# A change to a kernel

A Trainium2 kernel in raw Bass. Each change is traced through the code before it is run; then its result is given, and at the end why.

## The inputs

From the reference program:

~~~python
kernel_name = 'mk_dlrm_tower_d1_rec_r8_ab8b57'
~~~

The reference program's inputs, by name, type and shape:

~~~text
dense_ctx: float32 [1024, 16]
ids: int32 [1024, 26]
tbl_0: float32 [1000, 32]
tbl_1: float32 [12500, 32]
tbl_2: float32 [1250, 32]
tbl_3: float32 [1000, 32]
tbl_4: float32 [125000, 32]
tbl_5: float32 [12500, 32]
tbl_6: float32 [12500, 32]
tbl_7: float32 [1000, 32]
tbl_8: float32 [1000, 32]
tbl_9: float32 [1250, 32]
tbl_10: float32 [12500, 32]
tbl_11: float32 [1000, 32]
tbl_12: float32 [1000, 32]
tbl_13: float32 [1250, 32]
tbl_14: float32 [125000, 32]
tbl_15: float32 [12500, 32]
tbl_16: float32 [1250, 32]
tbl_17: float32 [1000, 32]
tbl_18: float32 [1250, 32]
tbl_19: float32 [12500, 32]
tbl_20: float32 [1250, 32]
tbl_21: float32 [125000, 32]
tbl_22: float32 [12500, 32]
tbl_23: float32 [1000, 32]
tbl_24: float32 [1250, 32]
tbl_25: float32 [125000, 32]
W_top1: float32 [272, 512]
b_top1: float32 [512]
W_top2: float32 [512, 256]
b_top2: float32 [256]
W_top3: float32 [256, 1]
L0_rec_W1: float32 [128, 26, 26]
L0_rec_b1: float32 [128]
L0_rec_W2: float32 [128, 128, 26]
L0_rec_b2: float32 [128]
~~~

## The kernel

This version passes the check below.

~~~python
import concourse.bass as bass
from concourse import mybir
from contextlib import ExitStack
F32 = mybir.dt.float32
I32 = mybir.dt.int32
ALU = mybir.AluOpType
ACT = mybir.ActivationFunctionType
BATCH, FIELDS, K, H = 1024, 26, 32, 128
DENSE, TOP1, TOP2 = 16, 512, 256
P = 128
TILES = BATCH // P
Q = P // K
R = P // Q
HALVES, RH = 2, R // 2
MID0, HIGH0 = 9, 15
LAST0 = 4
MIDS, HIGHS = HIGH0 - MID0, FIELDS - HIGH0
GROUPS = (range(HIGH0, FIELDS), range(MID0, HIGH0), range(LAST0, MID0), range(LAST0))
HOT = (0, 3, 8)
HOT0 = 3
HOT_N = (TILES - HOT0) * R
HOT_CHUNKS = 8
GATHERED = [[f for f in fs if f not in HOT] for fs in GROUPS]
assert HOT0 % 2 and all(fs == list(range(fs[0], fs[-1] + 1)) for fs in GATHERED) and len(HOT) <= HOT0
def triangle(n, first=0):
    return sum(n - a for a in range(first, n))
SMALL_PAIRS = 1 + MID0
HIGH_PAIRS = SMALL_PAIRS + triangle(MID0)
RECT = HIGH_PAIRS + triangle(FIELDS, HIGH0)
MID_PAIRS = RECT + HIGH0 * HIGHS
CORNER = MID_PAIRS + triangle(HIGH0, MID0)
US = CORNER + MID0 * MIDS
def small_at(a):
    return SMALL_PAIRS + sum(MID0 - x for x in range(a))
def mid_at(a):
    return MID_PAIRS + sum(HIGH0 - x for x in range(MID0, a))
def high_at(a):
    return HIGH_PAIRS + sum(FIELDS - x for x in range(HIGH0, a))
def rect_at(x, z):
    return RECT + x * HIGHS + z - HIGH0
def corner_at(s, m):
    return CORNER + s * MIDS + m - MID0
TRIANGLES = ([(a, small_at(a), MID0) for a in range(MID0)]
             + [(a, mid_at(a), HIGH0) for a in range(MID0, HIGH0)]
             + [(a, high_at(a), FIELDS) for a in range(HIGH0, FIELDS)])
ROW0 = (0, rect_at(MID0, HIGH0))
ROWS = (RECT, CORNER - ROW0[1])
ALL_ROWS = sum(ROWS)
COLS = (1 + FIELDS, 1 + HIGH0)
UNIT0 = (0, COLS[0])
SUM_UNITS = sum(COLS)
CROSS_UNIT = SUM_UNITS
CROSS_ROWS = MID0 * HIGHS
CORNER_S = (P - ROWS[1]) // MIDS
REST_UNIT = CROSS_UNIT + 1
REST_ROWS = (MID0 - CORNER_S) * MIDS
UNITS = REST_UNIT + 1
ONES_ROWS = ROWS[1] + CORNER_S * MIDS
SPARE = P - ROWS[1]
def first_row(m):
    return (m - MID0) * HIGHS
def packing():
    many = [m for m in range(MID0, HIGH0) if ROWS[1] - first_row(m) >= SPARE]
    packs = [(many[0], len(many), ROWS[1] - SPARE, ROWS[1], 0, 0)]
    rest = []
    for m in range(MID0, HIGH0):
        end = ROWS[1] - SPARE * (m in many)
        while end > first_row(m):
            rest.append((m, max(first_row(m), end - SPARE), end))
            end = rest[-1][1]
    used = [SPARE] * len(many) + [0] * (MID0 - len(many))
    for m, lo, hi in sorted(rest, key=lambda piece: piece[1] - piece[2]):
        host = next(x for x in range(MID0) if used[x] + hi - lo <= SPARE)
        packs.append((m, 1, lo, hi, host, used[host]))
        used[host] += hi - lo
    return packs, used
PACKS, USED = packing()
def z2_rows(unit):
    if unit < UNIT0[1]:
        return ROWS[0]
    x = unit - UNIT0[1] - 1
    return ROWS[1] + USED[x] if x < MID0 else 0
Z2_UNITS = [[u for u in range(UNIT0[c] + 1, UNIT0[c] + COLS[c]) if z2_rows(u)] for c in (0, 1)]
assert CROSS_ROWS + REST_ROWS <= P
PAIRS = FIELDS * FIELDS
BANK = 512
RPB = (4, 8)
LOOPS = TILES // 2 - 1
FILLS = [(c, r) for b in range(R // 8) for c, r in ((0, 8 * b), (0, 8 * b + 4), (1, 8 * b))]
FILLS[-3:] = FILLS[-1:] + FILLS[-3:-1]
PACKED_FILLS = len(FILLS) - 2
TURNS = -(-UNITS // 4)
assert max(ROWS) <= P and TURNS % 3 == 0 == len(FILLS) % 3
assert max(RPB[c] * COLS[c] * Q for c in (0, 1)) <= BANK and US <= BANK
def weights_of(u):
    if u == CROSS_UNIT:
        return None, RECT, CROSS_ROWS
    if u == REST_UNIT:
        return None, US - REST_ROWS, REST_ROWS
    if u == UNIT0[1]:
        return None, ROW0[1], ONES_ROWS
    c = int(u >= UNIT0[1])
    return (None if u in UNIT0 else u - UNIT0[c] - 1), ROW0[c], ROWS[c]
def dlrm_tower(nc, ids, hot_ids, table_row, tables, dense_t, w1, w2_t, vectors, wt1, wt2, out):
    with ExitStack() as ctx:
        def sb(name, shape, dt=F32):
            return ctx.enter_context(nc.sbuf_tensor(name, shape, dt))
        def sem(name):
            return ctx.enter_context(nc.semaphore(name))
        idx = [sb(f"idx{t}", [P, FIELDS], I32) for t in range(2)]
        rows = [sb(f"rows{t}", [P, FIELDS * K]) for t in range(2)]
        feats = sb("feats", [P, FIELDS, R])
        pairs = [sb(f"pairs{h}", [P, RH, ALL_ROWS]) for h in range(HALVES)]
        blocks = [sb(f"blocks{h}", [P, RH, COLS[0], Q]) for h in range(HALVES)]
        sums = sb("sums", [P, SUM_UNITS, P])
        s1 = sb("s1", [P, US])
        u_mem = sb("u_mem", [P, FIELDS, US])
        cross = sb("cross", [CROSS_ROWS + REST_ROWS, P])
        ident = sb("ident", [P, P])
        hot_idx = sb("hot_idx", [P, len(HOT), Q * HOT_N], I32)
        row_sb = sb("row_sb", [P, HOT_CHUNKS])
        hot_tables = [sb(f"hot_table{f}", [tables[f].shape[0] // HOT_CHUNKS, HOT_CHUNKS, K]) for f in HOT]
        one_hot = sb("one_hot", [P, HOT_CHUNKS, Q * HOT_N])
        hot_feats = sb("hot_feats", [P, len(HOT), HOT_N])
        vectors_sb = sb("vectors_sb", [P, 2 + TOP1 // P + 2 * (TOP2 // P)])
        b1_sb, b2_sb = vectors_sb[:, 0:1], vectors_sb[:, 1:2]
        bt1_sb = vectors_sb[:, 2:2 + TOP1 // P]
        bt2_sb = vectors_sb[:, 2 + TOP1 // P:2 + TOP1 // P + TOP2 // P]
        wt3_sb = vectors_sb[:, 2 + TOP1 // P + TOP2 // P:]
        b2k = sb("b2k", [P, 1])
        z_sb = sb("z_sb", [H, 2, P])
        h1_sb = sb("h1_sb", [P, TOP1 // P, P])
        h1_dense = sb("h1_dense", [P, TOP1 // P, BATCH])
        h2_sb = sb("h2_sb", [P, TOP2 // P, P])
        y_sb = sb("y_sb", [1, BATCH])
        wt1_z = sb("wt1_z", [H, 2, TOP1])
        wt1_d = sb("wt1_d", [P, TOP1])
        wt2_sb = sb("wt2_sb", [P, TOP1 // P, TOP2])
        dense_sb = sb("dense_sb", [P, BATCH])
        wr_mem = sb("wr_mem", [P, UNITS * H])
        w2_sb = wr_mem[:, 0:FIELDS * H].rearrange("i (j h) -> i j h", j=FIELDS)
        w1_sb = wr_mem[:, FIELDS * H:FIELDS * H + PAIRS].rearrange("i (a b) -> i a b", a=FIELDS)
        wr = wr_mem[:, :].rearrange("w (u h) -> w u h", h=H)
        banks = ctx.enter_context(nc.psum_tensor("banks", [P, 8, BANK], F32))
        feats_ps = banks[:, 0:2, :].rearrange("p b w -> p (b w)")[:, 0:FIELDS * R].rearrange(
            "p (f r) -> p f r", r=R)
        RING = (2, 3, 4)
        U_RING = (2, 3, 4, 5, 6, 7)
        z_ps = banks[:, 5, 0:2 * P].rearrange("h (l n) -> h l n", l=2)
        h1_ps = banks[:, 6, :].rearrange("h (m n) -> h m n", n=P)
        h2_ps = banks[:, 7, 0:TOP2 // P * P].rearrange("h (m n) -> h m n", n=P)
        y_ps = banks[0:1, 7, 3 * P:4 * P]
        DENSE_BANKS = (5, 6, 7)
        EARLY_DENSE = 3
        def dense_bank(n):
            return DENSE_BANKS[(n - EARLY_DENSE) % len(DENSE_BANKS)]
        HOT_BANKS = (4, 6, 6)
        DENSE_PARTS = [(m, b) for m in range(TOP1 // P) for b in range(BATCH // BANK)]
        Z1_BANK, H1_BANKS, H2_BANKS = 0, (2, 3, 4, 6), (7, 1)
        vectors_loaded = sem("vectors_loaded")
        w1_loaded = sem("w1_loaded")
        w2_loaded = [sem(f"w2_loaded{k}") for k in range(2)]
        dense_loaded = sem("dense_loaded")
        top_loaded = sem("top_loaded")
        ids_loaded = [sem(f"ids_loaded{t}") for t in range(2)]
        gathered = [[sem(f"gathered{t}_{n}") for n in range(len(GROUPS))] for t in range(2)]
        gather_started = sem("gather_started")
        ident_zeroed = sem("ident_zeroed")
        ident_made = sem("ident_made")
        s1_steps = sem("s1_steps")
        u_made = sem("u_made")
        u_kept = sem("u_kept")
        dense_zeroed = sem("dense_zeroed")
        zeroed = sem("zeroed")
        folds = sem("folds")
        hot_ids_loaded = [sem("first_hot_ids_loaded"), sem("more_hot_ids_loaded")]
        hot_tables_loaded = sem("hot_tables_loaded")
        hot_ready = sem("hot_ready")
        hot_made, hot_kept = sem("hot_made"), sem("hot_kept")
        late_gathered = [[sem(f"late_gathered{t}_{n}") for n in range(len(GROUPS))] for t in range(2)]
        feats_made = [sem(f"feats_made{n}") for n in range(len(GROUPS))]
        upper_made, all_made = feats_made[1], feats_made[-1]
        blocks_made = sem("blocks_made")
        pairs_made = sem("pairs_made")
        bank_filled = sem("bank_filled")
        bank_drained = sem("bank_drained")
        weights_moved = sem("weights_moved")
        cross_moved = sem("cross_moved")
        sums_packed = sem("sums_packed")
        dense_made, dense_kept = sem("dense_made"), sem("dense_kept")
        h1_added = sem("h1_added")
        z_made, z_kept = sem("z_made"), sem("z_kept")
        h1_made, h1_kept = sem("h1_made"), sem("h1_kept")
        h2_made, h2_kept = sem("h2_made"), sem("h2_kept")
        y_made, y_kept = sem("y_made"), sem("y_kept")
        last_z1_made, last_z1_kept = sem("last_z1_made"), sem("last_z1_kept")
        last_h1_made = sem("last_h1_made")
        last_h1_kept = [sem(f"last_h1_kept{m}") for m in range(TOP1 // P)]
        last_h2_made = sem("last_h2_made")
        last_h2_kept = [sem(f"last_h2_kept{m}") for m in range(TOP2 // P)]
        out_stored = sem("out_stored")
        LAST = (LOOPS, 1)
        def fill(g, t, k):
            return g * (2 * len(FILLS)) + (TURNS + t * len(FILLS) + k)
        def u(j, pair, *dims):
            return bass.AP(u_mem, j * US + pair, [[FIELDS * US, P], *map(list, dims)])
        block = ctx.enter_context(nc.Block())
        @block.sync
        def _(sp):
            def load_hot_ids(i):
                sp.dma_start(hot_idx[:, i, :], hot_ids[i:i + 1, :].broadcast_to([P, Q * HOT_N])).then_inc(
                    hot_ids_loaded[min(i, 1)], 16)
            sp.dma_start(idx[0][:, :], ids[0:P, :]).then_inc(ids_loaded[0], 16)
            sp.dma_start(vectors_sb[:, :], vectors).then_inc(vectors_loaded, 16)
            sp.dma_start(w1_sb.rearrange("i a b -> i (a b)"), w1).then_inc(w1_loaded, 16)
            sp.wait_ge(dense_zeroed, 2)
            sp.dma_start(wt1_d[0:DENSE, :], wt1[2 * H:2 * H + DENSE, :]).then_inc(dense_loaded, 16)
            sp.dma_start(dense_sb[0:DENSE, :], dense_t).then_inc(dense_loaded, 16)
            for k in range(2):
                if k == 1:
                    sp.dma_start(row_sb[:, :], table_row).then_inc(hot_ids_loaded[0], 16)
                    load_hot_ids(0)
                js = slice(k * FIELDS // 2, (k + 1) * FIELDS // 2)
                sp.dma_start(w2_sb[:, js, :].rearrange("i j h -> i (j h)"),
                             w2_t[:, js.start * H:js.stop * H]).then_inc(w2_loaded[k], 16)
            sp.dma_start(idx[1][:, :], ids[P:2 * P, :]).then_inc(ids_loaded[1], 16)
            sp.dma_start(wt1_z[:, :, :], wt1[0:2 * H, :].rearrange("(l h) n -> h l n", l=2)).then_inc(top_loaded, 16)
            for i in range(1, len(HOT)):
                load_hot_ids(i)
            for i, f in enumerate(HOT):
                sp.dma_start(hot_tables[i][:, :, :],
                             tables[f].rearrange("(p c) k -> p c k", c=HOT_CHUNKS)).then_inc(
                                 hot_tables_loaded, 16)
            sp.dma_start(wt2_sb[:, :, :], wt2.rearrange("(m h) n -> h m n", h=P)).then_inc(top_loaded, 16)
            def load_ids(g, t):
                sp.wait_ge(all_made, g * 2 + (t + 1))
                sp.dma_start(idx[t % 2][:, :],
                             ids[bass.ds(g * (2 * P) + (t + 2) * P, P), :]).then_inc(ids_loaded[t % 2], 16)
            def pack(units, moved):
                first = UNIT0[1] + 1
                for m, n, lo, hi, host, at in PACKS:
                    sp.dma_start(units[ROWS[1] + at:ROWS[1] + at + hi - lo, first + host:first + host + n, :],
                                 units[lo:hi, first + m:first + m + n, :]).then_inc(moved, 16)
            def move_sums(g, t):
                sp.wait_ge(bank_drained, fill(g, t, PACKED_FILLS))
                pack(sums, sums_packed)
                sp.wait_ge(bank_drained, fill(g, t + 1, 0))
                for to, ss, fs in ((sums[ROWS[1]:ONES_ROWS, UNIT0[1], :], range(CORNER_S), range(MID0, HIGH0)),
                                   (cross[0:CROSS_ROWS, :], range(MID0), range(HIGH0, FIELDS)),
                                   (cross[CROSS_ROWS:CROSS_ROWS + REST_ROWS, :], range(CORNER_S, MID0),
                                    range(MID0, HIGH0))):
                    sp.dma_start(to, sums[1 + ss.start:1 + ss.stop, 1 + fs.start:1 + fs.stop, :]).then_inc(
                        cross_moved, 16)
            sp.wait_ge(bank_drained, TURNS)
            pack(wr, weights_moved)
            sp.dma_start(wr[CROSS_ROWS:CROSS_ROWS + REST_ROWS, CROSS_UNIT, :],
                         wr[0:REST_ROWS, REST_UNIT, :]).then_inc(weights_moved, 16)
            sp.wait_ge(all_made, 1)
            sp.dma_start(idx[0][:, :], ids[2 * P:3 * P, :]).then_inc(ids_loaded[0], 16)
            move_sums(0, 0)
            load_ids(0, 1)
            move_sums(0, 1)
            with sp.Fori(1, LOOPS) as g:
                for t in range(2):
                    load_ids(g, t)
                    move_sums(g, t)
            move_sums(LOOPS, 0)
            move_sums(LOOPS, 1)
            sp.wait_ge(y_kept, TILES)
            sp.dma_start(out, y_sb[:, :]).then_inc(out_stored, 16)
            sp.wait_ge(out_stored, 16)
        @block.gpsimd
        def _(pool):
            pool.memset(dense_sb[:, :], 0.0).then_inc(dense_zeroed, 1)
            pool.memset(ident[:, :], 0.0).then_inc(ident_zeroed, 1)
            pool.wait_ge(ident_zeroed, 1)
            pool.affine_select(out=ident[:, :], in_=ident[:, :], compare_op=ALU.not_equal, fill=1.0,
                               base=0, pattern=[[-1, P]], channel_multiplier=1).then_inc(ident_made, 1)
            def gather(g, t, late=False):
                pool.wait_ge(ids_loaded[t % 2], (g + (t // 2 + 1)) * 16)
                pool.sem_inc(gather_started, 1)
                for n, fs in enumerate(GROUPS):
                    done = (late_gathered if late else gathered)[t % 2][n]
                    for f in GATHERED[n] if late else fs:
                        pool.indirect_dma_start(
                            rows[t % 2][:, f * K:(f + 1) * K], None, tables[f],
                            bass.IndirectOffsetOnAxis(ap=idx[t % 2][:, f:f + 1], axis=0),
                        ).then_inc(done, 16)
            for t in range(HOT0):
                gather(0, t)
            with pool.Fori(HOT0 // 2, LOOPS) as g:
                for t in (1, 2):
                    gather(g, t, late=True)
            gather(*LAST, late=True)
        @block.vector
        def _(dve):
            dve.memset(wt1_d[:, :], 0.0).then_inc(dense_zeroed, 1)
            dve.memset(s1[:, 1:SMALL_PAIRS], 0.0)
            dve.wait_ge(w1_loaded, 16)
            diagonal = w1_sb.rearrange("i a b -> i (a b)")[:, 0:PAIRS:FIELDS + 1]
            dve.tensor_scalar(diagonal, diagonal, 0.5, None, ALU.mult).then_inc(s1_steps, 1)
            dve.wait_ge(vectors_loaded, 16)
            dve.tensor_copy(s1[:, 0:1], b1_sb)
            dve.tensor_scalar(b2k[:, :], b2_sb, float(K), None, ALU.mult)
            w1_ba = w1_sb.rearrange("i a b -> i b a")
            def both_orders(place, a, b):
                n = (a.stop - a.start) * (b.stop - b.start)
                return dve.tensor_tensor(
                    s1[:, place:place + n].rearrange("i (a b) -> i a b", b=b.stop - b.start),
                    w1_sb[:, a, b], w1_ba[:, a, b], ALU.add)
            both_orders(CORNER, slice(0, MID0), slice(MID0, HIGH0))
            both_orders(RECT, slice(0, HIGH0), slice(HIGH0, FIELDS))
            dve.wait_ge(s1_steps, 1)
            for a, place, end in TRIANGLES:
                last = both_orders(place, slice(a, a + 1), slice(a, end))
            last.then_inc(s1_steps, 1)
            for h in range(HALVES):
                last = dve.memset(blocks[h][:, :, :, :].rearrange("p r c q -> p (r c q)"), 0.0)
            last.then_inc(zeroed, 1)
            dve.wait_ge(zeroed, 1)
            for h in range(HALVES):
                for q in range(Q):
                    dve.memset(blocks[h][q * K:(q + 1) * K, :, 0, q], 1.0)
                dve.memset(pairs[h][:, :, 0], 1.0)
            def add(to, part):
                return dve.tensor_tensor(to, to, part, ALU.add)
            def make_one_hot(i):
                if i == 0:
                    dve.wait_ge(hot_ids_loaded[0], 16 * 2)
                if i == 1:
                    dve.wait_ge(hot_ids_loaded[1], 16 * (len(HOT) - 1))
                if i:
                    dve.wait_ge(hot_made, i)
                size = tables[HOT[i]].shape[0] // HOT_CHUNKS
                for c in range(HOT_CHUNKS):
                    last = dve.tensor_scalar(one_hot[0:size, c, :], hot_idx[0:size, i, :], row_sb[0:size, c:c + 1],
                                             None, ALU.is_equal)
                last.then_inc(hot_ready, 1)
            def transpose(g, t, n, late=False):
                if late:
                    fs = slice(GATHERED[n][0], GATHERED[n][-1] + 1)
                    dve.wait_ge(late_gathered[t % 2][n], g * (16 * len(GATHERED[n])))
                else:
                    fs = slice(GROUPS[n].start, GROUPS[n].stop)
                    dve.wait_ge(gathered[t % 2][n], (g + (t // 2 + 1)) * (16 * len(GROUPS[n])))
                fk = slice(fs.start * K, fs.stop * K)
                dve.transpose(feats[:, fs, :].rearrange("p f r -> p (f r)"), rows[t % 2][:, fk])
                dve.transpose(feats_ps[:, fs, :].rearrange("p f r -> p (f r)"),
                              rows[t % 2][:, fk]).then_inc(feats_made[n], 1)
            def products(h, a, end, row):
                rs = slice(h * RH, (h + 1) * RH)
                bs = slice(HIGH0 if end == FIELDS and a < HIGH0 else a, end)
                n = bs.stop - bs.start
                return dve.tensor_tensor(
                    pairs[h][:, :, row:row + n].rearrange("p r w -> p w r"), feats_ps[:, bs, rs],
                    feats[:, a:a + 1, rs].broadcast_to([P, n, RH]), ALU.mult)
            def make_rows(h, n, columns=True):
                fs = GROUPS[n]
                if n == 1:
                    for m in fs:
                        products(h, m, FIELDS, ROWS[0] + (m - MID0) * HIGHS)
                if n >= 2:
                    rs = slice(h * RH, (h + 1) * RH)
                    for q in range(Q) if columns else ():
                        part = slice(q * K, (q + 1) * K)
                        dve.tensor_copy(blocks[h][part, :, 1 + fs.start:1 + fs.stop, q].rearrange("p r f -> p f r"),
                                        feats_ps[part, fs.start:fs.stop, rs])
                    dve.tensor_copy(pairs[h][:, :, 1 + fs.start:1 + fs.stop].rearrange("p r w -> p w r"),
                                    feats_ps[:, fs.start:fs.stop, rs])
                for a, place, end in TRIANGLES[fs.start:fs.stop]:
                    last = products(h, a, end, place if place < ROWS[0] else place - ROW0[1] + ROWS[0])
                return last
            def tile(g, t, late=False):
                dve.wait_ge(pairs_made, g * (2 * HALVES) + HALVES * t)
                dve.wait_ge(blocks_made, g * (2 * HALVES) + HALVES * t)
                if late:
                    for i, f in enumerate(HOT):
                        hot = hot_feats[:, i, bass.ds(g * (2 * R) + (t - HOT0) * R, R)]
                        dve.tensor_copy(feats[:, f, :], hot)
                        dve.tensor_copy(feats_ps[:, f, :], hot)
                def rows_of(n):
                    transpose(g, t, n, late)
                    dve.wait_ge(feats_made[n], g * 2 + (t + 1))
                def half_free(h):
                    dve.wait_ge(bank_filled, fill(g, t - 1, (h + 1) * len(FILLS) // HALVES))
                rows_of(0)
                half_free(0)
                make_rows(0, 0)
                rows_of(1)
                make_rows(0, 1)
                half_free(1)
                make_rows(1, 0)
                rows_of(2)
                make_rows(0, 2)
                rows_of(3)
                make_rows(0, 3).then_inc(pairs_made, 1)
                for n in (1, 2, 3):
                    last = make_rows(1, n)
                last.then_inc(pairs_made, 1)
            def add_dense(g, t):
                dve.wait_ge(h1_made, g * 2 + (t + 1))
                dve.tensor_tensor(h1_sb[:, :, :], h1_ps, h1_dense[:, :, bass.ds(g * (2 * P) + t * P, P)],
                                  ALU.add).then_inc(h1_added, 1)
            make_one_hot(0)
            S, M, Z = MID0, MIDS, HIGHS
            HALF_HIGH = HIGH0 + HIGHS // 2
            for a in range(MID0, HIGH0):
                dve.wait_ge(u_kept, a + 1)
                add(u(0, rect_at(a, HIGH0), (US, S), (1, Z)), u(a, rect_at(0, HIGH0), (Z, S), (1, Z)))
                last = add(u(0, mid_at(a), (US, S), (1, HIGH0 - a)), u(a, corner_at(0, a), (M, S), (1, HIGH0 - a)))
                if a > MID0:
                    add(u(MID0, rect_at(a, HIGH0), (US, a - MID0), (1, Z)),
                        u(a, rect_at(MID0, HIGH0), (Z, a - MID0), (1, Z)))
            for a in range(MID0):
                last = add(u(MID0, small_at(a), (US, M), (1, S - a)), u(a, corner_at(a, MID0), (1, M), (US, S - a)))
            last.then_inc(folds, 1)
            dve.wait_ge(folds, 1)
            for a in range(MID0, HIGH0 - 1):
                add(u(0, mid_at(a) + 1, (US, S), (1, HIGH0 - a - 1)), u(a + 1, corner_at(0, a), (M, S), (US, HIGH0 - a - 1)))
            for a in range(MID0 - 1):
                add(u(MID0, small_at(a) + 1, (US, M), (1, S - a - 1)), u(a, corner_at(a + 1, MID0), (1, M), (M, S - a - 1)))
            def first_of_small(zs):
                for a in range(MID0):
                    add(u(zs.start, small_at(a), (US, len(zs)), (1, S - a)),
                        u(a, rect_at(a, zs.start), (1, len(zs)), (US, S - a)))
            for a in range(HIGH0, FIELDS):
                dve.wait_ge(u_kept, a + 1)
                add(u(0, high_at(a), (US, HIGH0), (1, FIELDS - a)), u(a, rect_at(0, a), (Z, HIGH0), (1, FIELDS - a)))
                add(u(0, rect_at(MID0, a), (US, S), (Z, M)), u(a, corner_at(0, MID0), (M, S), (1, M)))
                if a == HALF_HIGH:
                    first_of_small(range(HIGH0, HALF_HIGH + 1))
                if a == FIELDS - 4:
                    transpose(0, 0, 0)
                if a == FIELDS - 2:
                    transpose(0, 0, 1)
            first_of_small(range(HALF_HIGH + 1, FIELDS))
            for a in range(MID0, HIGH0):
                last = add(u(a, rect_at(a, HIGH0), (Z, HIGH0 - a), (1, Z)), u(HIGH0, mid_at(a), (1, HIGH0 - a), (US, Z)))
            last.then_inc(folds, 1)
            dve.wait_ge(folds, 2)
            for a in range(HIGH0, FIELDS - 1):
                add(u(0, high_at(a) + 1, (US, HIGH0), (1, FIELDS - a - 1)), u(a + 1, rect_at(0, a), (Z, HIGH0), (US, FIELDS - a - 1)))
            for a in range(MID0 - 1):
                last = add(u(HIGH0, small_at(a) + 1, (US, Z), (1, S - a - 1)), u(a, rect_at(a + 1, HIGH0), (1, Z), (Z, S - a - 1)))
            last.then_inc(folds, 1)
            for n in range(2, len(GROUPS)):
                transpose(0, 0, n)
            for h in range(HALVES):
                for n in range(len(GROUPS)):
                    dve.wait_ge(feats_made[n], 1)
                    last = make_rows(h, n, columns=False)
                last.then_inc(pairs_made, 1)
            dve.wait_ge(dense_kept, BATCH // BANK * (TOP1 // P))
            for t in range(1, HOT0):
                if t < len(HOT):
                    make_one_hot(t)
                tile(0, t)
                add_dense(0, t - 1)
            dve.wait_ge(hot_kept, len(HOT))
            with dve.Fori(HOT0 // 2, LOOPS) as g:
                for t in (1, 2):
                    tile(g, t, late=True)
                    add_dense(g, t - 1)
            tile(*LAST, late=True)
            add_dense(LOOPS, 0)
            for m in range(1, TOP1 // P, 2):
                dve.wait_ge(last_h1_made, m + 1)
                dve.tensor_scalar(h1_sb[:, m, :], banks[:, H1_BANKS[m], 0:P], bt1_sb[:, m:m + 1], 0.0,
                                  ALU.add, ALU.max).then_inc(last_h1_kept[m], 1)
            dve.wait_ge(last_h2_made, 2)
            dve.tensor_scalar(h2_sb[:, 1, :], banks[:, H2_BANKS[1], 0:P], bt2_sb[:, 1:2], 0.0,
                              ALU.add, ALU.max).then_inc(last_h2_kept[1], 1)
        @block.tensor
        def _(pe):
            def dense_part(n):
                m, b = DENSE_PARTS[n]
                pe.matmul(banks[:, dense_bank(n), :], wt1_d[:, m * P:(m + 1) * P],
                          dense_sb[:, b * BANK:(b + 1) * BANK], start=True, stop=True).then_inc(dense_made, 1)
            pe.wait_ge(dense_loaded, 16 * 2)
            for n in range(EARLY_DENSE):
                dense_part(n)
            pe.wait_ge(s1_steps, 2)
            for j in range(FIELDS):
                if j % (FIELDS // 2) == 0:
                    pe.wait_ge(w2_loaded[j // (FIELDS // 2)], 16)
                if j >= len(U_RING):
                    pe.wait_ge(u_kept, j + 1 - len(U_RING))
                elif U_RING[j] in [dense_bank(n) for n in range(EARLY_DENSE)]:
                    pe.wait_ge(dense_kept, EARLY_DENSE)
                pe.matmul(banks[:, U_RING[j % len(U_RING)], 0:US], w2_sb[:, j, :], s1[:, :],
                          start=True, stop=True).then_inc(u_made, 1)
            def sums_fill(g, t, k):
                c, r0 = FILLS[k]
                if k % (len(FILLS) // HALVES) == 0:
                    pe.wait_ge(blocks_made, g * 4 + (2 * t + r0 // RH + 1))
                    pe.wait_ge(pairs_made, g * 4 + (2 * t + r0 // RH + 1))
                pe.wait_ge(bank_drained, fill(g, t, k - 2))
                width = COLS[c] * Q
                for r in range(r0, r0 + RPB[c]):
                    h, at_row = r // RH, c * ROWS[0]
                    last = pe.matmul(banks[0:ROWS[c], RING[k % 3], (r - r0) * width:(r - r0 + 1) * width],
                                     pairs[h][:, r % RH, at_row:at_row + ROWS[c]],
                                     blocks[h][:, r % RH, 0:COLS[c], :].rearrange("p c q -> p (c q)"),
                                     start=True, stop=True)
                last.then_inc(bank_filled, 1)
            def z2(units):
                for unit in units:
                    n = z2_rows(unit)
                    last = pe.matmul(z_ps[:, 1, :], wr[0:n, unit, :], sums[0:n, unit, :],
                                     start=(unit == Z2_UNITS[0][0]), stop=(unit == Z2_UNITS[1][-1]))
                return last
            def z1(z1_ps):
                pe.matmul(z1_ps, wr[0:ROWS[0], UNIT0[0], :], sums[0:ROWS[0], UNIT0[0], :], start=True, stop=False)
                pe.matmul(z1_ps, wr[0:ONES_ROWS, UNIT0[1], :], sums[0:ONES_ROWS, UNIT0[1], :],
                          start=False, stop=False)
                n = CROSS_ROWS + REST_ROWS
                return pe.matmul(z1_ps, wr[0:n, CROSS_UNIT, :], cross[:, :], start=False, stop=True)
            def z(g, t):
                pe.wait_ge(bank_drained, fill(g, t + 1, 0))
                z2(Z2_UNITS[0])
                pe.wait_ge(sums_packed, (g * 2 + (t + 1)) * (16 * len(PACKS)))
                z2(Z2_UNITS[1])
            def z_rest(g, t):
                pe.wait_ge(cross_moved, (g * 2 + (t + 1)) * (16 * 3))
                z1(z_ps[:, 0, :]).then_inc(z_made, 1)
            def hidden1(g, t):
                pe.wait_ge(z_kept, g * 2 + (t + 1))
                for m in range(TOP1 // P):
                    ms = slice(m * P, (m + 1) * P)
                    pe.matmul(h1_ps[:, m, :], wt1_z[:, 0, ms], z_sb[:, 0, :], start=True, stop=False)
                    last = pe.matmul(h1_ps[:, m, :], wt1_z[:, 1, ms], z_sb[:, 1, :], start=False, stop=True)
                last.then_inc(h1_made, 1)
            def hidden2(g, t):
                pe.wait_ge(h1_kept, g * 2 + (t + 1))
                for m in range(TOP2 // P):
                    for c in range(TOP1 // P):
                        last = pe.matmul(h2_ps[:, m, :], wt2_sb[:, c, m * P:(m + 1) * P], h1_sb[:, c, :],
                                         start=(c == 0), stop=(c == TOP1 // P - 1))
                last.then_inc(h2_made, 1)
            def output(g, t):
                pe.wait_ge(h2_kept, g * 2 + (t + 1))
                for c in range(TOP2 // P):
                    last = pe.matmul(y_ps, wt3_sb[:, c:c + 1], h2_sb[:, c, :],
                                     start=(c == 0), stop=(c == TOP2 // P - 1))
                last.then_inc(y_made, 1)
            def tile(g, t):
                for k in range(len(FILLS)):
                    sums_fill(g, t, k)
                    if k == 2:
                        hidden1(g, t - 1)
                hidden2(g, t - 1)
                z(g, t)
                output(g, t - 1)
                z_rest(g, t)
            def hot(i):
                pe.wait_ge(hot_tables_loaded, 16 * len(HOT))
                pe.wait_ge(hot_ready, i + 1)
                size = tables[HOT[i]].shape[0] // HOT_CHUNKS
                for c in range(HOT_CHUNKS):
                    for q in range(Q):
                        last = pe.matmul(banks[q * K:(q + 1) * K, HOT_BANKS[i], 0:HOT_N], hot_tables[i][:, c, :],
                                         one_hot[0:size, c, q * HOT_N:(q + 1) * HOT_N],
                                         start=(c == 0), stop=(c == HOT_CHUNKS - 1))
                last.then_inc(hot_made, 1)
            for n in range(EARLY_DENSE, len(DENSE_PARTS) - 1):
                if n - EARLY_DENSE >= len(DENSE_BANKS):
                    pe.wait_ge(dense_kept, n + 1 - len(DENSE_BANKS))
                else:
                    pe.wait_ge(u_kept, 1 + max(j for j in range(FIELDS)
                                               if U_RING[j % len(U_RING)] == dense_bank(n)))
                dense_part(n)
            pe.wait_ge(u_kept, FIELDS)
            hot(0)
            pe.wait_ge(ident_made, 1)
            pe.wait_ge(folds, 3)
            for k in range(TURNS):
                if RING[k % 3] == HOT_BANKS[0] and k < 3:
                    pe.wait_ge(hot_kept, 1)
                if k >= 3:
                    pe.wait_ge(bank_drained, k - 2)
                for unit in range(4 * k, min(4 * k + 4, UNITS)):
                    j, pair, n = weights_of(unit)
                    weights = s1[:, pair:pair + n] if j is None else u_mem[:, j, pair:pair + n]
                    last = pe.transpose(banks[0:n, RING[k % 3], (unit % 4) * H:(unit % 4 + 1) * H],
                                        weights, ident[:, :])
                last.then_inc(bank_filled, 1)
            for k in range(len(FILLS)):
                sums_fill(0, 0, k)
            pe.wait_ge(dense_kept, len(DENSE_PARTS) - 1)
            dense_part(len(DENSE_PARTS) - 1)
            pe.wait_ge(weights_moved, 16 * (len(PACKS) + 1))
            z(0, 0)
            z_rest(0, 0)
            pe.wait_ge(top_loaded, 16 * 2)
            for t in range(1, HOT0):
                if t < len(HOT):
                    hot(t)
                tile(0, t)
            with pe.Fori(HOT0 // 2, LOOPS) as g:
                for t in (1, 2):
                    tile(g, t)
            g, t = LAST
            for k in range(len(FILLS)):
                sums_fill(g, t, k)
                if k == 1:
                    hidden1(g, t - 1)
                elif k == 7:
                    hidden2(g, t - 1)
            output(g, t - 1)
            pe.wait_ge(bank_drained, fill(g, t + 1, 0))
            z2(Z2_UNITS[0])
            pe.wait_ge(sums_packed, TILES * (16 * len(PACKS)))
            z2(Z2_UNITS[1][:-3])
            pe.wait_ge(cross_moved, TILES * (16 * 3))
            z1(banks[:, Z1_BANK, 0:P]).then_inc(last_z1_made, 1)
            z2(Z2_UNITS[1][-3:]).then_inc(z_made, 1)
            pe.wait_ge(last_z1_kept, 1)
            for m, bank in enumerate(H1_BANKS):
                ms = slice(m * P, (m + 1) * P)
                pe.matmul(banks[:, bank, 0:P], wt1_z[:, 0, ms], z_sb[:, 0, :], start=True, stop=False)
                pe.matmul(banks[:, bank, 0:P], wt1_d[:, ms], dense_sb[:, BATCH - P:BATCH], start=False, stop=False)
            pe.wait_ge(z_kept, TILES)
            for m, bank in enumerate(H1_BANKS):
                pe.matmul(banks[:, bank, 0:P], wt1_z[:, 1, m * P:(m + 1) * P], z_sb[:, 1, :],
                          start=False, stop=True).then_inc(last_h1_made, 1)
            for c in range(TOP1 // P):
                pe.wait_ge(last_h1_kept[c], 1)
                for m, bank in enumerate(H2_BANKS):
                    last = pe.matmul(banks[:, bank, 0:P], wt2_sb[:, c, m * P:(m + 1) * P], h1_sb[:, c, :],
                                     start=(c == 0), stop=(c == TOP1 // P - 1))
                    if c == TOP1 // P - 1:
                        last.then_inc(last_h2_made, 1)
            for c in range(TOP2 // P):
                pe.wait_ge(last_h2_kept[c], 1)
                last = pe.matmul(y_ps, wt3_sb[:, c:c + 1], h2_sb[:, c, :],
                                 start=(c == 0), stop=(c == TOP2 // P - 1))
            last.then_inc(y_made, 1)
        @block.scalar
        def _(act):
            def keep_dense(n):
                m, b = DENSE_PARTS[n]
                act.wait_ge(dense_made, n + 1)
                act.activation(h1_dense[:, m, b * BANK:(b + 1) * BANK], banks[:, dense_bank(n), :],
                               ACT.Identity, bias=bt1_sb[:, m:m + 1]).then_inc(dense_kept, 1)
            act.wait_ge(vectors_loaded, 16)
            for n in range(EARLY_DENSE):
                keep_dense(n)
            for j in range(FIELDS):
                act.wait_ge(u_made, j + 1)
                act.activation(u_mem[:, j, :], banks[:, U_RING[j % len(U_RING)], 0:US], ACT.Copy).then_inc(u_kept, 1)
            def columns(h, lo, hi):
                for q in range(Q):
                    part = slice(q * K, (q + 1) * K)
                    last = act.activation(
                        blocks[h][part, :, 1 + lo:1 + hi, q].rearrange("p r f -> p f r"),
                        feats[part, lo:hi, h * RH:(h + 1) * RH], ACT.Copy)
                return last
            def make_blocks(g, t, halves=range(HALVES)):
                act.wait_ge(upper_made, g * 2 + (t + 1))
                for h in halves:
                    columns(h, MID0, FIELDS).then_inc(blocks_made, 1)
            def keep_hot(i):
                act.wait_ge(hot_made, i + 1)
                act.activation(hot_feats[:, i, :], banks[:, HOT_BANKS[i], 0:HOT_N], ACT.Copy).then_inc(hot_kept, 1)
            def drain(g, t, k):
                c, r0 = FILLS[k]
                act.wait_ge(bank_filled, fill(g, t, k + 1))
                act.activation(
                    sums[0:ROWS[c], UNIT0[c]:UNIT0[c] + COLS[c], r0 * Q:(r0 + RPB[c]) * Q].rearrange(
                        "w c (r q) -> w c r q", q=Q),
                    banks[0:ROWS[c], RING[k % 3], 0:RPB[c] * COLS[c] * Q].rearrange(
                        "w (r c q) -> w c r q", r=RPB[c], q=Q), ACT.Copy).then_inc(bank_drained, 1)
            def keep_z(g, t):
                act.wait_ge(z_made, g * 2 + (t + 1))
                act.activation(z_sb[:, 0, :], z_ps[:, 0, :], ACT.Copy)
                act.activation(z_sb[:, 1, :], z_ps[:, 1, :], ACT.Identity, bias=b2k[:, :]).then_inc(z_kept, 1)
            def keep_h1(g, t):
                act.wait_ge(h1_added, g * 2 + (t + 1))
                act.activation(h1_sb[:, :, :], h1_sb[:, :, :], ACT.Relu).then_inc(h1_kept, 1)
            def keep_h2(g, t):
                act.wait_ge(h2_made, g * 2 + (t + 1))
                for m in range(TOP2 // P):
                    last = act.activation(h2_sb[:, m, :], h2_ps[:, m, :], ACT.Relu, bias=bt2_sb[:, m:m + 1])
                last.then_inc(h2_kept, 1)
            def keep_y(g, t):
                act.wait_ge(y_made, g * 2 + (t + 1))
                act.activation(y_sb[:, bass.ds(g * (2 * P) + t * P, P)], y_ps, ACT.Copy).then_inc(y_kept, 1)
            def tile(g, t):
                keep_z(g, t - 1)
                for k in range(len(FILLS)):
                    drain(g, t, k)
                    if k == 2:
                        keep_h1(g, t - 1)
                keep_h2(g, t - 1)
                make_blocks(g, t + 1)
                keep_y(g, t - 1)
            act.wait_ge(zeroed, 1)
            for n in range(EARLY_DENSE, len(DENSE_PARTS) - 1):
                keep_dense(n)
            act.wait_ge(upper_made, 1)
            columns(0, MID0, FIELDS)
            keep_hot(0)
            for k in range(TURNS):
                act.wait_ge(bank_filled, k + 1)
                units = range(4 * k, min(4 * k + 4, UNITS))
                for n in sorted({weights_of(unit)[2] for unit in units}):
                    same = [unit for unit in units if weights_of(unit)[2] == n]
                    last = act.activation(
                        wr[0:n, same[0]:same[-1] + 1, :].rearrange("w u h -> w (u h)"),
                        banks[0:n, RING[k % 3], (same[0] % 4) * H:(same[-1] % 4 + 1) * H], ACT.Copy)
                last.then_inc(bank_drained, 1)
                if k == TURNS - 4:
                    act.wait_ge(all_made, 1)
                    columns(0, 0, MID0).then_inc(blocks_made, 1)
            columns(1, 0, FIELDS).then_inc(blocks_made, 1)
            for k in range(len(FILLS)):
                drain(0, 0, k)
            keep_dense(len(DENSE_PARTS) - 1)
            make_blocks(0, 1)
            for t in range(1, HOT0):
                if t < len(HOT):
                    keep_hot(t)
                tile(0, t)
            with act.Fori(HOT0 // 2, LOOPS) as g:
                for t in (1, 2):
                    tile(g, t)
            g, t = LAST
            keep_z(g, t - 1)
            for k in range(len(FILLS)):
                drain(g, t, k)
                if k == 4:
                    keep_h1(g, t - 1)
                elif k == 7:
                    keep_h2(g, t - 1)
            keep_y(g, t - 1)
            act.wait_ge(last_z1_made, 1)
            act.activation(z_sb[:, 0, :], banks[:, Z1_BANK, 0:P], ACT.Copy).then_inc(last_z1_kept, 1)
            act.wait_ge(z_made, TILES)
            act.activation(z_sb[:, 1, :], z_ps[:, 1, :], ACT.Identity, bias=b2k[:, :]).then_inc(z_kept, 1)
            for m in range(0, TOP1 // P, 2):
                act.wait_ge(last_h1_made, m + 1)
                act.activation(h1_sb[:, m, :], banks[:, H1_BANKS[m], 0:P], ACT.Relu,
                               bias=bt1_sb[:, m:m + 1]).then_inc(last_h1_kept[m], 1)
            act.wait_ge(last_h2_made, 1)
            act.activation(h2_sb[:, 0, :], banks[:, H2_BANKS[0], 0:P], ACT.Relu,
                           bias=bt2_sb[:, 0:1]).then_inc(last_h2_kept[0], 1)
            act.wait_ge(y_made, TILES)
            act.activation(y_sb[:, BATCH - P:BATCH], y_ps, ACT.Copy).then_inc(y_kept, 1)
def kernel(**inputs):
    import numpy as np
    import concourse.bacc as bacc
    from concourse.bass_utils import run_bass_kernel_spmd as run
    x = {name: np.asarray(a) for name, a in inputs.items()}
    ids = x["ids"].reshape(TILES, R, Q, FIELDS).transpose(0, 2, 1, 3).reshape(BATCH, FIELDS)
    hot_ids = ids.reshape(TILES, Q, R, FIELDS)[HOT0:, :, :, list(HOT)].transpose(3, 1, 0, 2).reshape(len(HOT), -1)
    table_row = np.arange(P * HOT_CHUNKS, dtype=np.float32).reshape(P, HOT_CHUNKS)
    arrays = {"ids": ids, "hot_ids": hot_ids, "table_row": table_row}
    for f in range(FIELDS):
        arrays[f"tbl_{f}"] = x[f"tbl_{f}"]
    arrays |= {
        "dense_t": x["dense_ctx"].T,
        "w1": x["L0_rec_W1"].reshape(H, PAIRS),
        "w2_t": x["L0_rec_W2"].transpose(1, 2, 0).reshape(H, FIELDS * H),
        "vectors": np.concatenate([x[name].reshape(-1) for name in (
            "L0_rec_b1", "L0_rec_b2", "b_top1", "b_top2", "W_top3")]).reshape(-1, P).T,
        "wt1": x["W_top1"],
        "wt2": x["W_top2"],
    }
    arrays = {name: np.ascontiguousarray(a) for name, a in arrays.items()}
    nc = bacc.Bacc("TRN2", target_bir_lowering=False, num_devices=1)
    aps = {n: nc.dram_tensor(f"in_{n}", a.shape, mybir.dt.from_np(a.dtype), kind="ExternalInput").ap()
           for n, a in arrays.items()}
    out = nc.dram_tensor("out_y", (1, BATCH), F32, kind="ExternalOutput").ap()
    tables = [aps.pop(f"tbl_{f}") for f in range(FIELDS)]
    dlrm_tower(nc, tables=tables, out=out, **aps)
    r = run(nc, [{f"in_{n}": a for n, a in arrays.items()}], core_ids=[0])
    return r.results[0]["out_y"].reshape(BATCH, 1)
~~~

## The check

Each version is built for the chip and then run in the instruction-level simulator with its race detector on. The run must end, and the outputs must be finite and agree with the reference within bounds. A version can fail by a data race, a semaphore race, a deadlock, NaN or inf, wrong values, a read of memory that it has not written, or a refusal by the build. The simulator fills memory that was never written with NaN and refuses most reads of bytes that still belong to an earlier tile. The race detector takes semaphore waits and drains, with what follows from them, as order. Queue order serves between TensorE's matmuls and transposes, except in the row-tile case below; on another engine it does not order a compute instruction's write after an earlier compute instruction's read, whatever the distance. It also counts as data races, when nothing orders them, two engines on one PSUM bank and 32-partition quadrant, reads included; two matmuls from different row tiles of one tiling mode into one bank and quadrant; and two Pool instructions in which different Q7 cores both read or both write the same 16 partitions, the cores being counted from each operand's start partition. A wait on an engine's compute instruction covers its earlier compute instructions. Most reads of SBUF or PSUM bytes last written under another tensor's name are refused, padding included.

## Change 1, to the kernel above

~~~diff
--- before.py
+++ after.py
@@ -151,7 +151,7 @@
         h2_ps = banks[:, 7, 0:TOP2 // P * P].rearrange("h (m n) -> h m n", n=P)
         y_ps = banks[0:1, 7, 3 * P:4 * P]
         DENSE_BANKS = (5, 6, 7)
-        EARLY_DENSE = 3
+        EARLY_DENSE = 2
         def dense_bank(n):
             return DENSE_BANKS[(n - EARLY_DENSE) % len(DENSE_BANKS)]
         HOT_BANKS = (4, 6, 6)
@@ -450,11 +450,12 @@
                     dve.wait_ge(feats_made[n], 1)
                     last = make_rows(h, n, columns=False)
                 last.then_inc(pairs_made, 1)
-            dve.wait_ge(dense_kept, BATCH // BANK * (TOP1 // P))
             for t in range(1, HOT0):
                 if t < len(HOT):
                     make_one_hot(t)
                 tile(0, t)
+                if t == 1:
+                    dve.wait_ge(dense_kept, len(DENSE_PARTS))
                 add_dense(0, t - 1)
             dve.wait_ge(hot_kept, len(HOT))
             with dve.Fori(HOT0 // 2, LOOPS) as g:
@@ -604,11 +605,10 @@
                 sums_fill(g, t, k)
                 if k == 1:
                     hidden1(g, t - 1)
-                elif k == 7:
-                    hidden2(g, t - 1)
-            output(g, t - 1)
+            hidden2(g, t - 1)
             pe.wait_ge(bank_drained, fill(g, t + 1, 0))
             z2(Z2_UNITS[0])
+            output(g, t - 1)
             pe.wait_ge(sums_packed, TILES * (16 * len(PACKS)))
             z2(Z2_UNITS[1][:-3])
             pe.wait_ge(cross_moved, TILES * (16 * 3))
@@ -730,8 +730,7 @@
                 drain(g, t, k)
                 if k == 4:
                     keep_h1(g, t - 1)
-                elif k == 7:
-                    keep_h2(g, t - 1)
+            keep_h2(g, t - 1)
             keep_y(g, t - 1)
             act.wait_ge(last_z1_made, 1)
             act.activation(z_sb[:, 0, :], banks[:, Z1_BANK, 0:P], ACT.Copy).then_inc(last_z1_kept, 1)
~~~

### Trace

1. Hunks in order.
 - `EARLY_DENSE` goes 3→2: rotates `dense_bank` over banks 5, 6, 7; loop bounds on PE and ACT follow, as does the U_RING guard.
 - DVE: the wait for `dense_kept` 8 moves from before tile 1 to after `tile(0, 1)`, before `add_dense(0, 0)`.
 - PE, last tile: `hidden2` moves after all fills, `output` after `z2(Z2_UNITS[0])`; banks 7 and 5.
 - ACT, last tile: `keep_h2` moves after all drains.

2. Bank map. `DENSE_PARTS` has 4·2 = 8 entries. `(n - 2) % 3` gives n=0→6, 1→7, 2→5, 3→6, 4→7, 5→5, 6→6, 7→7. Early parts 0 and 1 land in 6 and 7. Part 7 moves from bank 6 to bank 7.

3. Does the first U pass overwrite an unread early part? U_RING j=4 is bank 6 and j=5 bank 7; both take `pe.wait_ge(dense_kept, EARLY_DENSE)`, value 2. Bank 5 (j=3) has no earlier user. ACT keeps parts 0 and 1 before its `u_made` loop, so no cycle. Closed.

4. Parts 2..6. n=2 waits `u_kept` 22 (bank 5, last j=21), n=3 waits 23 (j=22), n=4 waits 24 (j=23). n=5 waits `dense_kept` 3, so part 2 has left bank 5; n=6 waits 4, so part 3 has left bank 6. ACT reaches `keep_dense(2)` after all 26 copies and `zeroed`, which DVE increments before its folds. Both sides use `range(2, 7)`. Part 7 follows `pe.wait_ge(dense_kept, 7)`, so banks 5, 6 and 7 are all read out.

5. Who uses those banks next? `z(0, 0)` writes bank 5 after that wait for 7: safe. `hot(1)` writes bank 6. Formerly part 7 sat there and the DVE wait ahead of `make_one_hot(1)` covered it through `hot_ready`. Is bank 6 now exposed by the removal? Its last dense tenant is part 6, already covered by the wait for 7 on PE itself. That wait also separates the different matmul shapes in this bank.

6. Bank 7 after part 7: next writer is `hidden2(0, 0)`, which waits `h1_kept` 1. ACT's order is `keep_dense(7)`, `make_blocks`, `keep_hot(1)`, `keep_z`, drains, `keep_h1`; waiting on the last covers the first. `hidden1(0, 0)` into bank 6 waits `z_kept` 1, issued after `keep_hot(1)`. `hot(2)` waits `hot_ready` 3, incremented after `add_dense(0, 0)` read bank 6. Closed.

7. DVE running ahead without the early wait. `make_one_hot(1)` waits `hot_made` 1 before rewriting `one_hot`. `tile(0, 1)` waits `pairs_made` 2 and `blocks_made` 2; the latter covers ACT's reads of `feats` and its block writes. FILLS has 12 entries, so `half_free(0)` waits TURNS+6 and `half_free(1)` TURNS+12 before pairs or DVE block columns are overwritten. Banks 0 and 1 have no other user here. `h1_dense` is first read in `add_dense(0, 0)`, directly after the moved wait of 8. That value needs ACT's tile 0 drains, fed by PE fills needing `pairs_made` 2, `blocks_made` 2 and, through `bank_drained`, ACT's earlier drains: no cycle. ACT alone increments `dense_kept`.

8. Last tile, LAST=(3,1), progress. PE: fills 0..11 with `hidden1` after k=1, then `hidden2` waits `h1_kept` 7. ACT: `keep_h1` after drain 4 waits `h1_added` 7; DVE's `add_dense(3, 0)` follows its last tile, which needs no LAST drain. ACT finishes drain 11, then `keep_h2` waits `h2_made` 7, given by `hidden2`. PE's drained wait is met before that. `output` waits `h2_kept` 7; `keep_y` waits `y_made` 7; then ACT waits `last_z1_made`, which PE issues later. No cycle.

9. Does `output` inside the open z2 group break the accumulation? `y_ps` is bank 7, z_ps bank 5; the Trainium skill's PSUM page limits a first-matmul clear to its own bank and quadrants. The bits in bank 5 stay. Bank 5 itself was free: `hidden1` waited `z_kept` 7.

10. Later bank and buffer reuse. H1 bank 6: `h1_kept` 7 implies DVE's read ended. Banks 2, 3, 4: drained wait. Bank 7 in the final hidden layer: `last_h1_kept[0]` comes from ACT after `keep_h2` and `keep_y`. Bank 0: `pairs_made` 16 was waited in fill 6. `h1_sb` rewrites wait `last_h1_made`, after `hidden2` on PE; `h2_sb` rewrites wait `last_h2_made`, after `output`. `hidden2` into bank 7 against the previous `keep_y`: `h1_kept` 7 comes after it on ACT. Closed.

11. Forecast: no fault found. The riskiest change is `hot(1)` into bank 6 without the early DVE wait; `pe.wait_ge(dense_kept, len(DENSE_PARTS) - 1)` together with part 7 in bank 7 closes it. A pass is expected.

Verdict before the run: it passes the check (chance of passing: 94 in 100).

### Result

The version passed the check.

## Why change 1 passed

A near version failed with a data race:

~~~text
PsumBankConflict: PSUM bank conflict (core 0): PE WRITE(banks) and the earlier Activation READ(banks) both use PSUM bank 6, partitions 0-31, and nothing orders them: the earlier instruction is Activation instruction #73 and engine PE is only synchronized with Activation instructions through #72.
Prior Instruction I-2927 : ACT Activation wait:S[dense_made]>=8 out=[dt.float32@h1_dense_set+3584:[[4096, 128], [1, 512]]] in=[dt.float32@banks_set+3072:[[4096, 128], [1, 512]], dt.float32@vectors_sb_set+5:[[10, 128], [1, 1]], 1, 0] func=ActivationFunctionType.Identity  update:S[dense_kept]++1
[cut]
~~~

From that version to this one:

~~~diff
--- before.py
+++ after.py
@@ -152,5 +152,5 @@
         y_ps = banks[0:1, 7, 3 * P:4 * P]
         DENSE_BANKS = (5, 6, 7)
-        EARLY_DENSE = 3
+        EARLY_DENSE = 2
         def dense_bank(n):
             return DENSE_BANKS[(n - EARLY_DENSE) % len(DENSE_BANKS)]
@@ -606,9 +606,8 @@
                 if k == 1:
                     hidden1(g, t - 1)
-                elif k == 7:
-                    hidden2(g, t - 1)
-            output(g, t - 1)
+            hidden2(g, t - 1)
             pe.wait_ge(bank_drained, fill(g, t + 1, 0))
             z2(Z2_UNITS[0])
+            output(g, t - 1)
             pe.wait_ge(sums_packed, TILES * (16 * len(PACKS)))
             z2(Z2_UNITS[1][:-3])
@@ -732,6 +731,5 @@
                 if k == 4:
                     keep_h1(g, t - 1)
-                elif k == 7:
-                    keep_h2(g, t - 1)
+            keep_h2(g, t - 1)
             keep_y(g, t - 1)
             act.wait_ge(last_z1_made, 1)
~~~

The weak place is the removal of `dve.wait_ge(dense_kept, BATCH // BANK * (TOP1 // P))` from before `make_one_hot(1)`. Through `hot_ready` that wait kept `hot(1)`, whose output is bank 6, behind ACT's read of dense part 7.

In the near version `EARLY_DENSE = 3` gives part 7 bank index (7 − 3) % 3 = 1, bank 6. Its message shows this read: wait `dense_made` 8, source offset 3072 = 6 · 512, target 3584 = 3 · 1024 + 512, the last part. PE is ordered only through Activation #72, likely the last tile 0 drain, and #73 is the read. The PE writer is not named; likely it is `hot(1)`, at q = 0 for partitions 0-31.

With `EARLY_DENSE = 2`, part 7 gets (7 − 2) % 3 = 2, bank 7. Bank 6 last held part 6, whose read is covered by `pe.wait_ge(dense_kept, len(DENSE_PARTS) - 1)`, value 7, on PE itself. Bank 7's next writer, `hidden2(0, 0)`, waits `h1_kept` 1, which ACT increments after `keep_dense(7)`.

The deciding rule, two engines on one bank and quadrant need order, stands in the check's text, the message and the PSUM skill page. The two hunks on the last tile do not touch this pair.

On a chip. No chip run of this version is shown, and a pass in the simulator leaves that open.

The trace in hindsight. The forecast was right. Steps 2 and 5 decided it: part 7 in bank 7, and the wait for 7 covering part 6 before `hot(1)` writes bank 6. Step 6 closed the new tenancy of bank 7 through `h1_kept` 1. Recounted and holding: the bank map, `u_kept` 22, 23, 24, `dense_kept` 3 and 4, 12 fills, `h1_added` 7 and `pairs_made` 16. The pass settles, in the simulator, step 7's doubt about the moved `dense_kept` wait of 8 and steps 8 to 10 on the reordered last tile. The near version's message confirms the hazard that step 5 named for bank 6.

To carry over. When a wait on one engine is moved later, find every PSUM bank whose reuse it ordered indirectly through other semaphores. Recompute the bank rotation for the last tenant, and check that the next writer's own waits cover that tenant's read.
